# A change to a kernel

A Trainium2 kernel in Tile. Each change is traced through the code before it is run; then its result is given, and at the end why.

## The inputs

From the reference program:

~~~python
kernel_name = 'mk_xattn_ffn_d2_seqx_r4_4a0068'
~~~

The reference program's inputs, by name, type and shape:

~~~text
x: float32 [16, 256, 256]
ctx_1024: float32 [16, 256, 256]
mask_Bx1xSxS2_ik1: int32 [16, 1, 256, 256]
L0_xattn_W_out: float32 [256, 256]
L0_xattn_b_out: float32 [256]
L0_ffn_w1: float32 [1024, 256]
L0_ffn_b1: float32 [1024]
L0_ffn_w2: float32 [256, 1024]
L0_ffn_b2: float32 [256]
L1_xattn_Wq: float32 [256, 256]
L1_xattn_bq: float32 [256]
L1_xattn_Wk: float32 [256, 256]
L1_xattn_bk: float32 [256]
L1_xattn_Wv: float32 [256, 256]
L1_xattn_bv: float32 [256]
L1_xattn_Wo: float32 [256, 256]
L1_xattn_bo: float32 [256]
L1_ffn_Wfc_s: float32 [256, 1024]
L1_ffn_bfc_s: float32 [1024]
L1_ffn_Wproj_s: float32 [1024, 256]
L1_ffn_bproj_s: float32 [256]
L1_ffn_Wr: float32 [256, 8]
L1_ffn_Wfc: float32 [8, 256, 1024]
L1_ffn_bfc: float32 [8, 1024]
L1_ffn_Wproj: float32 [8, 1024, 256]
L1_ffn_bproj: float32 [8, 256]
~~~

## The kernel

This version passes the check below. Parts that the changes do not touch are left out, as marked.

~~~python
from contextlib import ExitStack
import concourse.bass as bass
import concourse.tile as tile
from concourse import bass_isa, mybir
from concourse._compat import with_exitstack
from concourse.masks import make_identity
F32 = mybir.dt.float32
BF16 = mybir.dt.bfloat16
I32 = mybir.dt.int32
U32 = mybir.dt.uint32
AF = mybir.ActivationFunctionType
ALU = mybir.AluOpType
AX = mybir.AxisListType
PSUM = bass.MemoryType.PSUM
DRAM = bass.MemoryType.DRAM
P = 128
LN_EPS = 1e-5
Q_EPS = 1e-8
MAGIC = 12582912.0
MASKED = -(2.0**62) * 1.359375
@with_exitstack
def tile_kernel(ctx: ExitStack, tc: tile.TileContext, io: dict, out: bass.AP):
    nc = tc.nc
    x_d, ctx_d, mask_d = io["x"], io["ctx_1024"], io["mask_Bx1xSxS2_ik1"]
    B, S, D = x_d.shape
    H, HD = 16, 16
    DC = D // P
    QT = S // P
    NT = B * QT
    F = io["L0_ffn_w1"].shape[0]
    FC = F // P
    NE = io["L1_ffn_Wr"].shape[1]
    TB = 4
    NB = NT // TB
    BPB = TB // QT
    TOPK = 6
    scale = 1.0 / float(D) ** 0.5
    big = ctx.enter_context(tc.tile_pool(name="big", bufs=1))
    const = ctx.enter_context(tc.tile_pool(name="const", bufs=1))
    small = ctx.enter_context(tc.tile_pool(name="small", bufs=4))
    until_moe = ctx.enter_context(ExitStack())
    early = until_moe.enter_context(tc.tile_pool(name="early", bufs=1, side="right"))
    kx = until_moe.enter_context(tc.tile_pool(name="kx", bufs=3, side="right"))
    dram = ctx.enter_context(tc.tile_pool(name="dram", bufs=1, space=DRAM))
    x = big.tile([P, NT, D], F32, tag="x", name="x")
    def load_x(b0, b1):
        for b in range(b0, min(b1, B)):
            nc.sync.dma_start(
                x[:, b * QT : (b + 1) * QT, :], x_d[b].rearrange("(t p) d -> p t d", p=P)
            )
    load_x(0, 1)
    ident = const.tile([P, P], F32, name="ident")
    make_identity(nc, ident)
    ones16 = const.tile([P, P], BF16, name="ones16")
    nc.vector.memset(ones16, 1.0)
    ident16 = const.tile([P, P], BF16, name="ident16")
    nc.vector.tensor_copy(ident16, ident)
    ones = const.tile([P, P], F32, name="ones")
    nc.vector.memset(ones, 1.0)
    ST = 256
    MT = (2 * NT * P) // ST + NE - 1
    woutT = early.tile([P, DC, D], F32, name="woutT")
    w1T = early.tile([P, DC, F], BF16, name="w1T")
    w2T = early.tile([P, FC, D], BF16, name="w2T")
    sw1 = early.tile([P, FC], F32, name="sw1")
    def ln_stats(mv, t):
        st = small.tile([P, 6], F32, tag="bn", name=f"bn_{t}")
        nc.vector.bn_stats(st, x[:, t, :])
        nc.vector.bn_aggr(mv[:, t, :], st)
    def ln_rstd(rstd, mv, t0, n, who):
        ve = small.tile([P, n], F32, tag="ve", name=f"ve_{who}_{t0}")
        nc.vector.tensor_scalar(ve, mv[:, t0 : t0 + n, 1], LN_EPS, None, ALU.add)
        sq = small.tile([P, n], F32, tag="sq", name=f"sq_{who}_{t0}")
        nc.scalar.activation(sq, ve, AF.Sqrt)
        r = small.tile([P, n], F32, tag="r0", name=f"r0_{who}_{t0}")
        nc.vector.reciprocal(r, sq)
        u = small.tile([P, n], F32, tag="r1", name=f"r1_{who}_{t0}")
        nc.vector.tensor_mul(u, r, r)
        nc.vector.tensor_mul(u, u, ve)
        nc.vector.tensor_scalar(u, u, -0.5, 1.5, ALU.mult, ALU.add)
        nc.vector.tensor_mul(rstd[:, t0 : t0 + n], r, u)
    def ln_apply(dst, mv, rstd, t):
        nc.vector.tensor_scalar(
            dst, x[:, t, :], mv[:, t, 0:1], rstd[:, t : t + 1], ALU.subtract, ALU.mult
        )
    def new_stats(who):
        mv = const.tile([P, NT, 2], F32, tag="mv_" + who, name="mv_" + who)
        rstd = const.tile([P, NT], F32, tag="rstd_" + who, name="rstd_" + who)
        return mv, rstd
# ... lines 90 to 93 left out
    rmax1 = early.tile([P, NT], F32, name="rmax1")
    wkq = early.tile([P, DC, D], F32, name="wkq")
    wvo = early.tile([P, DC, D], F32, name="wvo")
    bkq = early.tile([P, DC], F32, name="bkq")
    kbq = early.tile([P, DC], F32, name="kbq")
    bvo3 = early.tile([P, D], BF16, name="bvo3")
    csum = early.tile([P, DC, B], F32, name="csum")
    with tc.tile_pool(name="pa", bufs=2) as pa, tc.tile_pool(
        name="ps_w", bufs=3, space=PSUM
    ) as ps_w, tc.tile_pool(name="ps_o", bufs=1, space=PSUM) as ps_o, tc.tile_pool(
        name="ps_m", bufs=1, space=PSUM
    ) as ps_m, tc.manual_schedule(engines={mybir.EngineType.PE}):
        def mtile(shape, name, dtype=F32):
            return ps_m.tile(shape, dtype, tag="m", name=name)
        def columns():
            bt = mtile([P, n_rows], "bt")
            nc.tensor.transpose(bt, brows, ident[:n_rows, :n_rows])
            nc.vector.tensor_copy(bcol, bt)
            yield
        def prep_wout():
            wraw = pa.tile([P, DC, D], F32, tag="wout", bufs=1, name="wout_raw")
            nc.gpsimd.dma_start(wraw, io["L0_xattn_W_out"].rearrange("(c p) d -> p c d", p=P))
            yield
            for ec in range(DC):
                tp = mtile([P, DC, P], f"wo_t{ec}")
                for dc in range(DC):
                    nc.tensor.transpose(tp[:, dc, :], wraw[:, ec, dc * P : (dc + 1) * P], ident)
                nc.scalar.copy(woutT[:, :, ec * P : (ec + 1) * P], tp)
                yield
        def quant_weight(w_d, wT, s, who):
            n_out, n_in = w_d.shape
            oc_n, ic_n = n_out // P, n_in // P
            w = pa.tile([P, oc_n, n_in], F32, tag="wraw", bufs=1, name="w_" + who)
# ... lines 127 to 130 left out
            r = small.tile([P, oc_n], F32, tag="wr" + who, bufs=1, name="r_" + who)
            nc.vector.reciprocal(r, s)
            q = pa.tile([P, oc_n, n_in], BF16, tag="wq", bufs=1, name="q_" + who)
# ... lines 134 to 150 left out
        sw2 = early.tile([P, DC], F32, name="sw2")
        def turned(w, wT, who):
            for ec in range(DC):
                tp = mtile([P, DC, P], f"{who}_t{ec}")
                for c in range(DC):
                    nc.tensor.transpose(tp[:, c, :], w[:, c, ec * P : (ec + 1) * P], ident)
                nc.scalar.copy(wT[:, ec, :], tp.rearrange("p c q -> p (c q)"))
                yield
# ... lines 159 to 184 left out
        def pair_weights():
            wT = [
                pa.tile([P, DC, D], F32, tag="turned", bufs=2, name=f"turned{i}") for i in range(2)
# ... lines 188 to 193 left out
            wvT = pa.tile([P, DC, D], F32, tag="turned", bufs=2, name="turned2")
# ... lines 195 to 197 left out
            for ec in range(DC):
                bvb = pa.tile([P, P], F32, tag="dg", bufs=1, name=f"bvb{ec}")
# ... lines 200 to 203 left out
            left = pa.tile([P, D], F32, tag="bvo", bufs=1, name="bvo")
            nc.vector.tensor_tensor(left, pw, bo_row, ALU.add)
            nc.vector.memset(bvo3, 0.0)
            for i in range(3):
                part = pa.tile([P, D], BF16, tag="bvo_part", bufs=1, name=f"bvo_part{i}")
# ... lines 209 to 213 left out
        def background():
            yield from prep_wout()
            yield from columns()
            yield from quant_weight(io["L0_ffn_w1"], w1T, sw1, "w1")
            yield from quant_weight(io["L0_ffn_w2"], w2T, sw2, "w2")
            yield from pair_weights()
        def stats0(b0, b1):
            t0, t1 = b0 * QT, b1 * QT
            for t in range(t0, t1):
                ln_stats(mv0, t)
            ln_rstd(rstd0, mv0, t0, t1 - t0, "0")
            nc.vector.tensor_scalar(rstd0[:, t0:t1], rstd0[:, t0:t1], scale, None, ALU.mult)
        G = H // 4
        HP = 32
        cxps = [pa.tile([P, QT, H, HP], F32, tag=f"cxp{i}", bufs=1, name=f"cxp{i}") for i in range(4)]
        qps = [pa.tile([P, QT, H, HP], F32, tag=f"qp{i}", bufs=1, name=f"qp{i}") for i in range(2)]
# ... lines 230 to 247 left out
        def clear_slots(j0, j1, after):
            with tc.issue_after(after):
                for j in range(j0, min(j1, MT)):
                    nc.gpsimd.dma_start(
                        xs_d[j * ST : (j + 1) * ST, :].rearrange("(t p) d -> p t d", p=P), zero
                    )
        seqs = {}
        def prep(b):
            cx = pa.tile([P, QT, D], F32, tag="cx", bufs=2, name=f"cx{b}")
            nc.sync.dma_start(cx, ctx_d[b].rearrange("(t p) d -> p t d", p=P))
            mi = pa.tile([P, QT, S], I32, tag="mi", name=f"mi{b}")
# ... lines 259 to 265 left out
            mb = pa.tile([P, QT, S], BF16, tag="mb", bufs=3, name=f"mb{b}")
# ... lines 267 to 278 left out
            kT = pa.tile([P, G, S], F32, tag="kT", bufs=3, name=f"kT{b}")
            qT = pa.tile([P, G, S], F32, tag="qT", name=f"qT{b}")
            mbT = pa.tile([P, QT, S], BF16, tag="mbT", bufs=3, name=f"mbT{b}")
            mx = small.tile([P, QT, H], F32, tag="mx", name=f"mx{b}")
# ... lines 283 to 299 left out
        def largest(b, r):
            pr = seqs[b]
            qt, gp = divmod(r, 2)
            sps = [ps_w.tile([P, 2, 2, S], F32, tag="w", name=f"sp{b}_{r}_{j}") for j in range(2)]
# ... lines 304 to 313 left out
            for j in range(4):
                for g in range(2):
                    h = 4 * (2 * gp + g) + j
                    junk = pa.tile([P, S], BF16, tag="junk", name=f"junk{b}_{r}_{h}")
# ... lines 318 to 327 left out
        def shift(b):
            pr = seqs[b]
            with tc.high_priority():
                nc.vector.tensor_scalar(
                    pr["qp"][:, :, :, HD], pr["mx"], -1.0, None, ALU.mult
                )
            pr["qTa"] = pa.tile([P, G, S], F32, tag="qTa", name=f"qTa{b}")
            turn(pr["qTa"], pr["qp"], 0, f"qTa0_{b}")
            yield
            turn(pr["qTa"], pr["qp"], 2, f"qTa2_{b}")
            yield
        def weights(b, g, pTs):
            pr = seqs[b]
            tps = [ps_w.tile([P, 2, QT, S], F32, tag="w", name=f"st{b}_{g}_{i}") for i in range(2)]
# ... lines 342 to 362 left out
            for i in range(2):
                pT = pa.tile([P, 2, QT, S], F32, tag="pT", bufs=4, name=f"pT{b}_{g}_{i}")
# ... lines 365 to 367 left out
        def values(b, g, pTs):
            pr = seqs[b]
            if g == 0:
                pr["oT"] = pa.tile([P, G, S], F32, tag="oT", name=f"oT{b}")
            if g % 2 == 0:
                pr["o"] = ps_o.tile([P, 2, S], F32, tag="o", name=f"o{b}_{g}")
# ... lines 374 to 385 left out
        def finish(b):
            pr = seqs.pop(b)
            o = pa.tile([P, QT, H, HD], F32, tag="o", name=f"on{b}")
            for t in range(QT):
# ... lines 390 to 396 left out
                ri = small.tile([P, H], F32, tag="ri", name=f"ri{b}_{t}")
# ... lines 398 to 414 left out
            onT = pa.tile([P, DC, QT, P], F32, tag="onT", name=f"onT{b}")
# ... lines 416 to 427 left out
                nc.vector.tensor_tensor(xb, pp, xb, ALU.add)
            for t in range(QT):
                ln_stats(mv1, b * QT + t)
            nc.vector.tensor_reduce(
                rmax1[:, b * QT : (b + 1) * QT], xb, axis=AX.X, op=ALU.max
            )
            yield
        def piece(gen):
            if gen is not None:
                next(gen, None)
        stats0(0, 1)
        first_prep = prep(0)
        piece(first_prep)
        load_x(1, 2)
        stats0(1, 2)
        for _ in first_prep:
            pass
        first_prep = prep(1)
        for r in range(4):
            largest(0, r)
            piece(first_prep)
        piece(first_prep)
        load_x(2, 5)
        vecs = [
            (io["L0_ffn_b1"], FC),
            (io["L0_ffn_b2"], DC),
            (io["L1_xattn_bq"], DC),
            (io["L1_xattn_bk"], DC),
            (io["L1_xattn_bv"], DC),
            (io["L1_ffn_bfc_s"], FC),
        ]
        n_rows = sum(n for _, n in vecs)
        brows = early.tile([n_rows, P], F32, name="brows")
        at, cols = 0, []
        for v_d, n in vecs:
            nc.sync.dma_start(brows[at : at + n, :], v_d.rearrange("(r q) -> r q", q=P))
            cols.append(at)
            at += n
        bcol = const.tile([P, n_rows], F32, name="bcol")
        C_B1, C_B2, C_BQ, C_BK, C_BV, C_BFS = cols
        def row_bcast(name):
            t = early.tile([P, D], F32, name="row_" + name)
            nc.sync.dma_start(t, io[name].partition_broadcast(P))
            return t
        bout_row = row_bcast("L0_xattn_b_out")
        bo_row = row_bcast("L1_xattn_bo")
        def load_w(name, eng):
            t = early.tile([P, DC, D], F32, name="w_" + name)
            eng.dma_start(t, io[name].rearrange("(c p) e -> p c e", p=P))
            return t
        wk = load_w("L1_xattn_Wk", nc.sync)
        wv = load_w("L1_xattn_Wv", nc.sync)
        wq = load_w("L1_xattn_Wq", nc.gpsimd)
        wo = load_w("L1_xattn_Wo", nc.gpsimd)
        wr = early.tile([P, DC, NE], F32, name="wr")
        nc.gpsimd.dma_start(wr, io["L1_ffn_Wr"].rearrange("(c p) e -> p c e", p=P))
        bproj = const.tile([NE + 1, D], F32, name="bproj")
        nc.gpsimd.dma_start(bproj[:NE, :], io["L1_ffn_bproj"])
        nc.gpsimd.dma_start(
            bproj[NE : NE + 1, :], io["L1_ffn_bproj_s"].rearrange("(o d) -> o d", o=1)
        )
        zsel = early.tile([P, 2 * B - 1], F32, name="zsel")
        nc.vector.memset(zsel, 0.0)
        nc.vector.memset(zsel[:, B - 1 : B], 1.0 / D)
        avg = early.tile([B, B], F32, name="avg")
        nc.vector.memset(avg, 1.0 / B)
        iota_l = early.tile([B, S], F32, name="iota_l")
        nc.gpsimd.iota(
            iota_l, pattern=[[1, S]], base=0, channel_multiplier=0, allow_small_or_imprecise_dtypes=True
        )
        iota_j = const.tile([P, MT], F32, name="iota_j")
        nc.gpsimd.iota(
            iota_j, pattern=[[1, MT]], base=0, channel_multiplier=0, allow_small_or_imprecise_dtypes=True
        )
        before = const.tile([P, P], F32, name="before")
        nc.gpsimd.memset(before, 1.0)
        nc.gpsimd.affine_select(
            out=before, in_=before, pattern=[[1, P]], compare_op=ALU.is_gt, fill=0.0, base=0, channel_multiplier=-1
        )
        XW = D + 2
        xs_d = dram.tile([MT * ST, XW], F32, name="xs_d")
        ys_d = dram.tile([2 * (NT * P + ST), D], F32, name="ys_d")
        iota_e = const.tile([P, NE], F32, name="iota_e")
        nc.gpsimd.iota(
            iota_e, pattern=[[1, NE]], base=0, channel_multiplier=0, allow_small_or_imprecise_dtypes=True
        )
        iota_p = const.tile([NE, 1], F32, name="iota_p")
        nc.gpsimd.iota(
            iota_p, pattern=[[0, 1]], base=0, channel_multiplier=1, allow_small_or_imprecise_dtypes=True
        )
        bfc8 = const.tile([NE, F], F32, name="bfc8")
        nc.gpsimd.dma_start(bfc8, io["L1_ffn_bfc"])
        zero = early.tile([P, ST // P, XW], F32, name="zero")
        nc.gpsimd.memset(zero, 0.0)
        nc.gpsimd.iota(
            zero[:, :, 0],
            pattern=[[2 * P, ST // P]],
            base=2 * NT * P,
            channel_multiplier=2,
            allow_small_or_imprecise_dtypes=True,
        )
        rest = background()
        piece(rest)
        stats0(2, 5)
        load_x(5, 9)
        for _ in shift(0):
            pass
        largest(1, 0)
        pend = None
        for b in range(B + 1):
            nxt = prep(b + 2) if b + 2 < B else None
            fin = finish(b - 1) if b > 0 else None
            shf = shift(b + 1) if b + 1 < B else None
            for r in range(4):
                n = 4 * b + r + 5
                jobs = [(nxt, nxt, nxt), (nxt, fin, fin), (nxt, fin, fin), (rest, shf, shf)][r]
                if n < 4 * B:
                    largest(*divmod(n, 4))
                piece(jobs[0])
                if pend is not None:
                    values(*pend)
                piece(jobs[1])
                pend = (b, r, []) if b < B else None
                wts = weights(*pend) if b < B else None
                piece(wts)
                piece(jobs[2])
                piece(wts)
                if r % 2 == 0:
                    piece(rest)
                if r == 0 and b % 4 == 0 and b + 5 < B:
                    stats0(b + 5, min(b + 9, B))
                    load_x(b + 9, b + 13)
        for _ in rest:
            pass
    def all_max(dst, src, who):
        nc.gpsimd.partition_all_reduce(dst, src, P, bass_isa.ReduceOp.max)
    sc = ctx.enter_context(tc.tile_pool(name="sc", bufs=1))
    gp = until_moe.enter_context(tc.tile_pool(name="gp", bufs=1, side="right"))
    cTs = [
        (kx if b < 4 else gp).tile([P, QT * XW], F32, tag=f"cT{b}", bufs=1, name=f"cT{b}")[:, : DC * S].rearrange(
            "p (c s) -> p c s", c=DC
        )
        for b in range(B)
    ]
    EARLY_V = 2
    until_keys = ctx.enter_context(ExitStack())
    gq = until_keys.enter_context(tc.tile_pool(name="gq", bufs=1, side="right"))
    gT = gq.tile([P, B, DC, S], F32, name="gT")
    with tc.tile_pool(name="pb", bufs=2) as pb, tc.tile_pool(
        name="ps_h", bufs=2, space=PSUM
    ) as ps_h, tc.tile_pool(name="ps_b", bufs=2, space=PSUM) as ps_b, tc.tile_pool(
        name="ps_y", bufs=2, space=PSUM
    ) as ps_y:
        ln_rstd(rstd1, mv1, 0, NT, "1")
        g0 = sc.tile([P, NT], F32, name="g0")
        nc.vector.tensor_tensor(g0, rmax1, mv1[:, :, 0], ALU.subtract)
        nc.vector.tensor_mul(g0, g0, rstd1)
        g1 = sc.tile([P, 1], F32, name="g1")
        nc.vector.tensor_reduce(g1, g0, axis=AX.X, op=ALU.max)
        s_in = sc.tile([P, 1], F32, name="s_in")
        all_max(s_in, g1, "in")
        nc.vector.tensor_scalar(s_in, s_in, Q_EPS, 1.0 / 255.0, ALU.max, ALU.mult)
        r_in = sc.tile([P, 1], F32, name="r_in")
        nc.vector.reciprocal(r_in, s_in)
        s1 = sc.tile([P, FC], F32, name="s1")
        nc.vector.tensor_scalar(s1, sw1, s_in, None, ALU.mult)
        bq1 = sc.tile([P, FC], F32, name="bq1")
        nc.vector.reciprocal(bq1, s1)
        nc.vector.tensor_mul(bq1, bq1, bcol[:, C_B1 : C_B1 + FC])
        nc.vector.tensor_scalar(bq1, bq1, MAGIC, MAGIC, ALU.add, ALU.subtract)
        nc.vector.tensor_mul(bq1, bq1, s1)
        rq = sc.tile([P, NT], F32, name="rq")
        nc.vector.tensor_scalar(rq, rstd1, r_in, None, ALU.mult)
        qT = pb.tile([P, DC, NT * P], BF16, tag="qT", bufs=1, name="qT")
        hmax = sc.tile([P, FC, NB], F32, name="hmax")
        def first(blk, ph, fc):
            for c in range(DC):
                nc.tensor.matmul(
                    ph,
                    w1T[:, c, fc * P : (fc + 1) * P],
                    qT[:, c, blk * 512 : (blk + 1) * 512],
                    start=(c == 0),
                    stop=(c == DC - 1),
                )
        def keys1(b):
            cx = kx.tile([P, QT, D], F32, tag="cx", name=f"ck{b}")
            nc.sync.dma_start(cx, ctx_d[b].rearrange("(t p) d -> p t d", p=P))
            tp = ps_b.tile([P, DC, QT, P], F32, tag="b", name=f"ctp{b}")
            for c in range(DC):
                for t in range(QT):
                    nc.tensor.transpose(tp[:, c, t, :], cx[:, t, c * P : (c + 1) * P], ident)
            cT = cTs[b]
            for c in range(DC):
                nc.scalar.activation(
                    cT[:, c, ::-1],
                    tp[:, c].rearrange("p t q -> p (t q)"),
                    AF.Copy,
                    accum_out=csum[:, c, b : b + 1],
                )
            pk = ps_b.tile([P, DC, S], F32, tag="b", name=f"pk{b}")
            for oc in range(DC):
                for ic in range(DC):
                    nc.tensor.matmul(
                        pk[:, oc, :],
                        wkq[:, ic, oc * P : (oc + 1) * P],
                        cT[:, ic, :],
                        start=(ic == 0),
                        stop=(ic == DC - 1),
                    )
            for oc in range(DC):
                nc.scalar.activation(
                    gT[:, b, oc, ::-1], pk[:, oc, :], AF.Identity, bias=bkq[:, oc : oc + 1]
                )
        def values1(b, pool, tag):
            pv = pool.tile([P, QT, D], F32, tag=tag, name=f"pv{b}")
            for t in range(QT):
                nc.tensor.matmul(pv[:, t, :], ones16[:65, :], bvo3[:65, :], start=True, stop=False)
                for c in range(DC):
                    nc.tensor.matmul(
                        pv[:, t, :],
                        cTs[b][:, c, t * P : (t + 1) * P],
                        wvo[:, c, :],
                        start=False,
                        stop=(c == DC - 1),
                    )
            nc.scalar.copy(cTs[b], pv)
        keyed = iter(range(B))
        for _ in range(2):
            keys1(next(keyed))
        for b in range(EARLY_V):
            values1(b, ps_b, "b")
        for blk in range(NB):
            qi = pb.tile([P, TB, D], BF16, tag="qi", name=f"qi{blk}")
            for i in range(TB):
                t = blk * TB + i
                u = pb.tile([P, D], F32, tag="u", bufs=4, name=f"u{t}")
                ln_apply(u, mv1, rq, t)
                nc.vector.tensor_scalar(u, u, MAGIC, MAGIC, ALU.add, ALU.max)
                nc.vector.tensor_scalar(qi[:, i, :], u, MAGIC, 255.0, ALU.subtract, ALU.min)
            for c in range(DC):
                tp = ps_b.tile([P, TB, P], BF16, tag="b", name=f"qtp{blk}_{c}")
                for i in range(TB):
                    nc.tensor.transpose(tp[:, i, :], qi[:, i, c * P : (c + 1) * P], ident16)
                nc.scalar.copy(
                    qT[:, c, blk * 512 : (blk + 1) * 512], tp.rearrange("p i q -> p (i q)")
                )
            for f0 in range(0, FC, 2):
                ph = ps_h.tile([P, 2, 512], F32, tag="h", name=f"ph1_{blk}_{f0}")
                for f in range(2):
                    first(blk, ph[:, f, :], f0 + f)
                nc.vector.tensor_reduce(
                    hmax[:, f0 : f0 + 2, blk], ph, axis=AX.X, op=ALU.max
                )
                if f0 == 2 or (f0 == 6 and blk % 2 == 0):
                    keys1(next(keyed))
        for b in keyed:
            keys1(b)
        m1 = sc.tile([P, FC], F32, name="m1")
        nc.vector.tensor_reduce(m1, hmax, axis=AX.X, op=ALU.max)
        nc.vector.tensor_mul(m1, m1, s1)
        nc.vector.tensor_tensor(m1, m1, bq1, ALU.add)
        m2 = sc.tile([P, 1], F32, name="m2")
        nc.vector.tensor_reduce(m2, m1, axis=AX.X, op=ALU.max)
        s_h = sc.tile([P, 1], F32, name="s_h")
        all_max(s_h, m2, "h")
        nc.vector.tensor_scalar(s_h, s_h, Q_EPS, 1.0 / 255.0, ALU.max, ALU.mult)
        r_h = sc.tile([P, 1], F32, name="r_h")
        nc.vector.reciprocal(r_h, s_h)
        a1 = sc.tile([P, FC], F32, name="a1")
        nc.vector.tensor_scalar(a1, s1, r_h, None, ALU.mult)
        c1 = sc.tile([P, FC], F32, name="c1")
        nc.vector.tensor_scalar(c1, bq1, r_h, None, ALU.mult)
        s2 = sc.tile([P, DC], F32, name="s2")
        nc.vector.tensor_scalar(s2, sw2, s_h, None, ALU.mult)
        bq2 = sc.tile([P, DC], F32, name="bq2")
        nc.vector.reciprocal(bq2, s2)
        nc.vector.tensor_mul(bq2, bq2, bcol[:, C_B2 : C_B2 + DC])
        nc.vector.tensor_scalar(bq2, bq2, MAGIC, MAGIC, ALU.add, ALU.subtract)
        nc.vector.tensor_mul(bq2, bq2, s2)
        def hidden(blk, hq, f0):
            ph = ps_h.tile([P, 2, 512], F32, tag="h", name=f"ph2_{blk}_{f0}")
            for f in range(2):
                fc = f0 + f
                first(blk, ph[:, f, :], fc)
                h32 = pb.tile([P, 512], F32, tag="h32", bufs=4, name=f"h32_{blk}_{fc}")
                nc.scalar.activation(
                    h32,
                    ph[:, f, :],
                    AF.Relu,
                    bias=c1[:, fc : fc + 1],
                    scale=a1[:, fc : fc + 1],
                )
                nc.vector.tensor_scalar(hq[:, fc, :], h32, MAGIC, MAGIC, ALU.add, ALU.subtract)
        def second(blk, hq):
            yT = pb.tile([P, DC, 512], F32, tag="yT", name=f"yT{blk}")
            for c in range(DC):
                py = ps_y.tile([P, 512], F32, tag="y", name=f"py{blk}_{c}")
                for fc in range(FC):
                    nc.tensor.matmul(
                        py,
                        w2T[:, fc, c * P : (c + 1) * P],
                        hq[:, fc, :],
                        start=(fc == 0),
                        stop=(fc == FC - 1),
                    )
                nc.scalar.activation(
                    yT[:, c, :], py, AF.Identity, bias=bq2[:, c : c + 1], scale=s2[:, c : c + 1]
                )
                yield
            for i0 in range(0, TB, 2):
                t = blk * TB + i0
                tp = ps_b.tile([P, 2, D], F32, tag="b", name=f"ytp{blk}_{i0}")
                for i in range(2):
                    for c in range(DC):
                        nc.tensor.transpose(
                            tp[:, i, c * P : (c + 1) * P],
                            yT[:, c, (i0 + i) * P : (i0 + i + 1) * P],
                            ident,
                        )
                nc.vector.tensor_tensor(x[:, t : t + 2, :], tp, x[:, t : t + 2, :], ALU.add)
                for i in range(2):
                    ln_stats(mv2, t + i)
                if i0 + 2 == TB:
                    ln_rstd(rstd2, mv2, blk * TB, TB, "2")
                yield
        pend = None
        for blk in range(NB + 1):
            hq = pb.tile([P, FC, 512], BF16, tag="hq", name=f"hq{blk}") if blk < NB else None
            for f0 in range(0, FC, 2):
                if blk < NB:
                    hidden(blk, hq, f0)
                if pend is not None:
                    next(pend, None)
            pend = second(blk, hq) if blk < NB else None
    sw = ctx.enter_context(tc.tile_pool(name="sw", bufs=1))
    def load_expert(e):
        fc_d = io["L1_ffn_Wfc_s"] if e < 0 else io["L1_ffn_Wfc"][e]
        pj_d = io["L1_ffn_Wproj_s"] if e < 0 else io["L1_ffn_Wproj"][e]
        wf = sw.tile([P, DC, F], F32, tag="wf", name=f"wf{e}")
        nc.sync.dma_start(wf, fc_d.rearrange("(c p) f -> p c f", p=P))
        wp = sw.tile([P, FC, D], F32, tag="wp", name=f"wp{e}")
        nc.sync.dma_start(wp, pj_d.rearrange("(c p) d -> p c d", p=P))
        return wf, wp
    shared_w = load_expert(-1)
    W = S + P
    md = dram.tile([B, P, W], F32, name="md")
    banks = ctx.enter_context(ExitStack())
    ps_c = banks.enter_context(tc.tile_pool(name="ps_c", bufs=3, space=PSUM))
    ps_d = banks.enter_context(tc.tile_pool(name="ps_d", bufs=2, space=PSUM))
    ps_r = banks.enter_context(tc.tile_pool(name="ps_r", bufs=1, space=PSUM))
    pr = ps_r.tile([B, S], F32, tag="r", name="pr")
    with tc.tile_pool(name="pc", bufs=2) as pc:
        def diagonals(b, skew):
            nc.tensor.matmul(
                pr, zsel[:, B - 1 - b : 2 * B - 1 - b], skew, start=(b == 0), stop=(b == B - 1)
            )
        queue = []
        for blk in range(NB):
            xn = pc.tile([P, TB, D], F32, tag="xn", name=f"xn2_{blk}")
            for i in range(TB):
                ln_apply(xn[:, i, :], mv2, rstd2, blk * TB + i)
            q = pc.tile([P, DC, BPB, W], F32, tag="q", name=f"q{blk}")
            for c in range(DC):
                tp = ps_c.tile([P, BPB, QT, P], F32, tag="c", name=f"x2tp{blk}_{c}")
                for i in range(TB):
                    nc.tensor.transpose(
                        tp[:, i // QT, i % QT, :], xn[:, i, c * P : (c + 1) * P], ident
                    )
                nc.vector.tensor_copy(
                    q[:, c, :, :S], tp.rearrange("p b t q -> p b (t q)")
                )
                nc.scalar.copy(q[:, c, :, S:], tp[:, :, 0, :])
            for i in range(BPB):
                b = blk * BPB + i
                pm = ps_d.tile([P, S], F32, tag="d", name=f"pm{b}")
                n = 0
                for j in range(QT):
                    for c in range(DC):
                        nc.tensor.matmul(
                            pm,
                            gT[:, b, c, j * P : (j + 1) * P],
                            q[:, c, i, j * P : j * P + S],
                            start=(n == 0),
                            stop=(n == QT * DC - 1),
                        )
                        n += 1
                m = pc.tile([P, W], F32, tag="m", bufs=3, name=f"m{b}")
                nc.vector.tensor_copy(m[:, :S], pm)
                nc.scalar.copy(m[:, S:], pm[:, :P])
                nc.sync.dma_start(md[b], m)
                skew = pc.tile([P, S], F32, tag="skew", bufs=5, name=f"skew{b}")
                src = md[b]
                nc.sync.dma_start(skew, bass.AP(src.tensor, src.offset, [[W + 1, P], [1, S]]))
                queue.append((b, skew))
            while len(queue) > 3:
                diagonals(*queue.pop(0))
        for args in queue:
            diagonals(*args)
        for b in range(EARLY_V, B):
            values1(b, ps_c, "c")
    until_keys.close()
    with tc.tile_pool(name="pt", bufs=1) as pc:
        r = pc.tile([B, S], F32, tag="r", bufs=1, name="r")
        pk = ps_d.tile([B, 1], F32, tag="d", name="pconst")
        bkb = pc.tile([P, DC, B], F32, name="bkb")
        for c in range(DC):
            nc.vector.tensor_scalar(
                bkb[:, c, :],
                bcol[:, C_BK + c : C_BK + c + 1].to_broadcast([P, B]),
                float(S),
                None,
                ALU.mult,
            )
        for c in range(DC):
            nc.tensor.matmul(
                pk, csum[:, c, :], kbq[:, c : c + 1], start=(c == 0), stop=False
            )
        for c in range(DC):
            nc.tensor.matmul(
                pk,
                bkb[:, c, :],
                bcol[:, C_BQ + c : C_BQ + c + 1],
                start=False,
                stop=(c == DC - 1),
            )
        kconst = pc.tile([B, 1], F32, name="kconst")
        nc.vector.tensor_scalar(kconst, pk, 1.0 / D, None, ALU.mult)
        nc.vector.tensor_scalar(r, pr, kconst, None, ALU.add)
        pm = ps_r.tile([B, S], F32, tag="r", name="pmean")
        nc.tensor.matmul(pm, avg, r, start=True, stop=True)
        mean = pc.tile([B, S], F32, tag="mean", bufs=1, name="mean")
        nc.vector.tensor_copy(mean, pm)
        top = pc.tile([B, 8], F32, tag="top", bufs=1, name="top")
        nc.vector.max(top, mean)
        idx = pc.tile([B, 8], U32, tag="idx", bufs=1, name="idx")
        nc.vector.max_index(idx, top, mean)
        idf = pc.tile([B, 8], F32, tag="idf", bufs=1, name="idf")
        nc.vector.tensor_copy(idf, idx)
        sel = pc.tile([B, S], F32, tag="sel", bufs=1, name="sel")
        nc.vector.tensor_scalar(sel, iota_l, idf[:, 0:1], None, ALU.is_equal)
        for k in range(1, TOPK):
            nc.vector.scalar_tensor_tensor(
                sel, iota_l, idf[:, k : k + 1], sel, ALU.is_equal, ALU.add
            )
        off = pc.tile([B, S], F32, tag="off", bufs=1, name="off")
        nc.vector.tensor_scalar(off, sel, -1.0, 3.0e38, ALU.add, ALU.mult)
        z = pc.tile([B, S], F32, tag="z", bufs=1, name="z")
        nc.vector.tensor_tensor(z, r, off, ALU.add)
        zm = pc.tile([B, 1], F32, tag="zm", bufs=1, name="zm")
        nc.vector.tensor_reduce(zm, z, axis=AX.X, op=ALU.max)
        nc.vector.tensor_scalar(z, z, zm, -1.0e4, ALU.subtract, ALU.max)
        nc.scalar.activation(z, z, AF.Exp)
        zs = pc.tile([B, 1], F32, tag="zs", bufs=1, name="zs")
        nc.vector.tensor_reduce(zs, z, axis=AX.X, op=ALU.add)
        nc.vector.reciprocal(zs, zs)
        cw = pc.tile([B, 2, S], F32, tag="cw", bufs=1, name="cw")
        for i in range(2):
            nc.vector.tensor_scalar(cw[:, i, ::-1], z, zs, None, ALU.mult)
        cd = dram.tile([B, 2 * S], F32, name="cd")
        nc.sync.dma_start(cd, cw.rearrange("b i s -> b (i s)"))
    late = ctx.enter_context(tc.tile_pool(name="late", bufs=1))
    with tc.tile_pool(name="pe", bufs=2) as pc:
        xnT = late.tile([P, DC, NT * P], F32, name="xnT")
        xn3 = []
        plg = ps_r.tile([P, NT, NE], F32, tag="lg", name="plg")
        def delays(b):
            cm = pc.tile([P, QT, S], F32, tag="cm", bufs=3, name=f"cm{b}")
            src = cd[b]
            nc.sync.dma_start(
                cm, bass.AP(src.tensor, src.offset, [[1, P], [P, QT], [1, S]])
            )
            po = ps_d.tile([P, QT, D], F32, tag="d", name=f"po{b}")
            for i in range(QT):
                for t in range(QT):
                    nc.tensor.matmul(
                        po[:, i, :],
                        cm[:, t, i * P : (i + 1) * P],
                        cTs[b][:, t, :],
                        start=(t == 0),
                        stop=(t == QT - 1),
                    )
            xb = x[:, b * QT : (b + 1) * QT, :]
            nc.vector.tensor_tensor(xb, po, xb, ALU.add)
            for t in range(QT):
                ln_stats(mv3, b * QT + t)
        def norm3(blk):
            ln_rstd(rstd3, mv3, blk * TB, TB, "3")
            xn = []
            for b in range(blk * BPB, (blk + 1) * BPB):
                rows = (kx if b < 4 else gp).tile(
                    [P, QT, XW], F32, tag=f"cT{b}", bufs=1, name=f"xn3_{b}"
                )
                nc.gpsimd.iota(
                    rows[:, :, 0],
                    pattern=[[2 * P, QT]],
                    base=2 * P * QT * b,
                    channel_multiplier=2,
                    allow_small_or_imprecise_dtypes=True,
                )
                xn3.append(rows)
                xn += [rows[:, t, 1 : 1 + D] for t in range(QT)]
            for i in range(TB):
                ln_apply(xn[i], mv3, rstd3, blk * TB + i)
            for c in range(DC):
                tp = ps_c.tile([P, TB, P], F32, tag="c", name=f"x3tp{blk}_{c}")
                for i in range(TB):
                    nc.tensor.transpose(tp[:, i, :], xn[i][:, c * P : (c + 1) * P], ident)
                nc.any.tensor_copy(
                    xnT[:, c, blk * 512 : (blk + 1) * 512], tp.rearrange("p i q -> p (i q)")
                )
            for i in range(TB):
                t = blk * TB + i
                for c in range(DC):
                    nc.tensor.matmul(
                        plg[:, t, :],
                        xnT[:, c, t * P : (t + 1) * P],
                        wr[:, c, :],
                        start=(c == 0),
                        stop=(c == DC - 1),
                    )
        for blk in range(NB):
            for i in range(BPB):
                delays(blk * BPB + i)
            if blk > 0:
                norm3(blk - 1)
        norm3(NB - 1)
        lg = sc.tile([P, NT, NE], F32, name="lg")
        nc.vector.tensor_copy(lg, plg)
    banks.close()
    ps_f = ctx.enter_context(tc.tile_pool(name="ps_f", bufs=4, space=PSUM))
    ps_p = ctx.enter_context(tc.tile_pool(name="ps_p", bufs=2, space=PSUM))
    ps_g = ctx.enter_context(tc.tile_pool(name="ps_g", bufs=2, space=PSUM))
    md_ = ctx.enter_context(tc.tile_pool(name="md_", bufs=1))
    gate = md_.tile([P, NT, NE + 1], F32, name="gate")
    l8 = md_.tile([P, NT, 8], F32, name="l8")
    i8 = md_.tile([P, NT, 8], U32, name="i8")
    for t in range(NT):
        nc.vector.max(l8[:, t, :], lg[:, t, :])
        nc.vector.max_index(i8[:, t, :], l8[:, t, :], lg[:, t, :])
    if8 = md_.tile([P, NT, 2], F32, name="if8")
    nc.vector.tensor_copy(if8, i8[:, :, 0:2])
    iob = iota_e.unsqueeze(1).to_broadcast([P, NT, NE])
    hot = [md_.tile([P, NT, NE], F32, name=f"hot{k}") for k in range(2)]
    for k in range(2):
        nc.vector.tensor_tensor(
            hot[k], iob, if8[:, :, k : k + 1].to_broadcast([P, NT, NE]), ALU.is_equal
        )
    both = md_.tile([P, NT, NE], F32, name="both")
    nc.vector.tensor_tensor(both, hot[0], hot[1], ALU.add)
    cur, step = both, 1
    while step < NT:
        nxt = md_.tile([P, NT, NE], F32, tag="scan", bufs=2, name=f"scan{step}")
        nc.vector.tensor_copy(nxt[:, :step, :], cur[:, :step, :])
        nc.vector.tensor_tensor(nxt[:, step:, :], cur[:, step:, :], cur[:, : NT - step, :], ALU.add)
        cur, step = nxt, 2 * step
    rank = md_.tile([P, NT, NE], F32, name="rank")
    nc.vector.tensor_tensor(rank, cur, both, ALU.subtract)
    pq = ps_g.tile([P, 2, NE], F32, tag="g", name="pcount")
    nc.tensor.matmul(pq[:, 0, :], before, cur[:, NT - 1, :], start=True, stop=True)
    nc.tensor.matmul(pq[:, 1, :], ones, cur[:, NT - 1, :], start=True, stop=True)
    cnt = md_.tile([P, 2, NE], F32, name="cnt")
    nc.vector.tensor_copy(cnt, pq)
    nt_e = md_.tile([P, NE], F32, name="nt_e")
    nc.vector.tensor_scalar(nt_e, cnt[:, 1, :], 1.0 / ST, (ST - 1) / 2 / ST, ALU.mult, ALU.add)
    nc.vector.tensor_scalar(nt_e, nt_e, MAGIC, MAGIC, ALU.add, ALU.subtract)
    first_t = md_.tile([P, NE], F32, name="first_t")
    nc.vector.memset(first_t[:, 0:1], 0.0)
    for e in range(1, NE):
        nc.vector.tensor_tensor(
            first_t[:, e : e + 1], first_t[:, e - 1 : e], nt_e[:, e - 1 : e], ALU.add
        )
    off = md_.tile([P, NE], F32, name="off")
    nc.vector.scalar_tensor_tensor(off, first_t, float(ST), cnt[:, 0, :], ALU.mult, ALU.add)
    nc.vector.tensor_tensor(rank, rank, off.unsqueeze(1).to_broadcast([P, NT, NE]), ALU.add)
    slot = md_.tile([P, 2, NT], F32, name="slot")
    pick = md_.tile([P, NT, NE], F32, name="pick")
# ... lines 1004 to 1006 left out
    slot_i = md_.tile([P, 2, NT], U32, name="slot_i")
    nc.vector.tensor_copy(slot_i, slot)
    ge = md_.tile([P, MT, NE], F32, name="ge")
# ... lines 1010 to 1015 left out
    ej = md_.tile([P, MT], F32, name="ej")
    nc.vector.tensor_reduce(ej, ge, axis=AX.X, op=ALU.add)
    nc.vector.tensor_scalar(ej, ej, -1.0, None, ALU.add)
    ei = md_.tile([1, MT], I32, name="ei")
    nc.vector.tensor_copy(ei, ej[0:1, :])
    ed = md_.tile([P, NT], F32, name="ed")
    nc.vector.tensor_tensor(ed, l8[:, :, 1], l8[:, :, 0], ALU.subtract)
    nc.scalar.activation(ed, ed, AF.Exp)
    gw = md_.tile([P, NT, 2], F32, name="gw")
# ... lines 1025 to 1035 left out
    def scatter(t, after):
        if t % QT == 0:
            nc.vector.tensor_copy(xn3[t // QT][:, :, 1 + D], if8[:, t : t + QT, 0])
        for k in range(2):
# ... lines 1040 to 1047 left out
            tc.add_manual_dep(
                ins,
                after.name,
                mybir.DependencyInfo(mybir.DependencyClass.Sync, mybir.DependencyReason.DATA),
                reason="a batch with each unit",
            )
            scatters.append(ins)
    oneT = md_.tile([NE, MT], F32, name="oneT")
    nc.vector.tensor_scalar(oneT, ej[:NE, :], iota_p, None, ALU.is_equal)
    pq = ps_g.tile([P, FC, MT], F32, tag="g", name="pbias")
# ... lines 1058 to 1061 left out
    bsel = md_.tile([P, MT, FC], F32, name="bsel")
    nc.vector.tensor_copy(bsel.rearrange("p j f -> p f j"), pq)
    with tc.tile_pool(name="pd", bufs=2) as pd:
        first_acts = []
        def hidden_part(wf, rhs, bias, name):
            hT = pd.tile([P, FC, ST], F32, tag="hT", bufs=3, name="hT" + name)
            acts = []
            for fc in range(FC):
                ph = ps_f.tile([P, ST], F32, tag="f", name=f"pf{name}_{fc}")
# ... lines 1071 to 1086 left out
        NU = NT * P // ST
        U0 = 11
        gateTs = {}
        def shared_fc(u):
            return hidden_part(
                shared_w[0],
                xnT[:, :, u * ST : (u + 1) * ST],
                bcol[:, C_BFS : C_BFS + FC],
                f"s{u}",
            )
        def gates_turned(u, pool, bufs=2):
            t0 = 2 * u
            tp = ps_g.tile([NE + 1, 2, P], F32, tag="g", name=f"gtp{u}")
            for i in range(2):
                nc.tensor.transpose(tp[:, i, :], gate[:, t0 + i, :], ident)
            gateT = pool.tile([NE + 1, 2, P], F32, tag="gateT", bufs=bufs, name=f"gateT{u}")
            nc.vector.tensor_copy(gateT, tp)
            return gateT
        def shared_proj(u, hT):
# ... lines 1106 to 1108 left out
            po = ps_p.tile([P, 2, D], F32, tag="p", name=f"pps{u}")
# ... lines 1110 to 1120 left out
        def routed_fc(j):
            e = nc.sync.value_load(ei[0:1, j : j + 1], min_val=0, max_val=NE - 1)
            wf = mw.tile([P, DC, F], F32, tag="wf", name=f"wf{j}")
# ... lines 1124 to 1127 left out
            wp = mw.tile([P, FC, D], F32, tag="wp", name=f"wp{j}")
# ... lines 1129 to 1132 left out
            xj = pe.tile([P, 2, XW], F32, tag="xj", bufs=3, name=f"xj{j}")
# ... lines 1134 to 1136 left out
            for other in scatters:
                tc.add_manual_dep(
                    ins,
                    other.name,
                    mybir.DependencyInfo(mybir.DependencyClass.Sync, mybir.DependencyReason.DATA),
                    reason="any scatter may fill this tile",
                )
            tp = ps_g.tile([P, DC, 2, P], F32, tag="g", name=f"xjtp{j}")
# ... lines 1145 to 1147 left out
            xjT = pe.tile([P, DC, ST], F32, tag="xjT", name=f"xjT{j}")
            nc.vector.tensor_copy(xjT, tp.rearrange("p c t q -> p c (t q)"))
            to = pe.tile([P, 2], U32, tag="to", bufs=3, name=f"to{j}")
# ... lines 1151 to 1154 left out
        def routed_proj(j, wp, to, hT):
            po = ps_p.tile([P, 2, D], F32, tag="p", name=f"ppr{j}")
# ... lines 1157 to 1165 left out
            yj = pe.tile([P, 2, D], F32, tag="yj", name=f"yj{j}")
# ... lines 1167 to 1183 left out
        shared_proj(*pend)
        until_moe.close()
        mw = ctx.enter_context(tc.tile_pool(name="mw", bufs=2, side="right"))
        pe = ctx.enter_context(tc.tile_pool(name="pe_", bufs=2, side="right"))
# ... lines 1188 to 1196 left out
        def combine(u):
            t0 = 2 * u
            yg = pe.tile([P, 2, 2 * D], F32, tag="yg", bufs=5, name=f"yg{u}")
# ... lines 1200 to 1215 left out
        def leave(u):
            b, q0 = divmod(2 * u, QT)
            nc.sync.dma_start(
                out[b].rearrange("(t p) d -> p t d", p=P)[:, q0 : q0 + 2, :],
                x[:, 2 * u : 2 * u + 2, :],
            )
# ... lines 1222 to 1236 left out
_INS = [
# ... lines 1238 to 1245 left out
_OUTS = [((16, 256, 256), "float32")]
def kernel(**inputs):
    import numpy as _np
    import concourse.bacc as _bacc
    import concourse.tile as _tile
    from concourse import mybir as _mybir
    from concourse.bass_utils import run_bass_kernel_spmd as _run
    nc = _bacc.Bacc("TRN2", target_bir_lowering=False, num_devices=1)
    arrays, io = {}, {}
    for name in _INS:
        a = _np.ascontiguousarray(inputs[name])
        arrays[f"in_{name}_dram"] = a
        io[name] = nc.dram_tensor(
# ... lines 1259 to 1261 left out
    for i, (shape, dtype) in enumerate(_OUTS):
        dt = _mybir.dt.from_np(_np.dtype(dtype))
        outs.append(nc.dram_tensor(f"out_{i}_dram", shape, dt, kind="ExternalOutput").ap())
# ... lines 1265 to 1270 left out
~~~

## The check

Each version is built for the chip and then run in the instruction-level simulator with its race detector on. The run must end, and the outputs must be finite and agree with the reference within bounds. A version can fail by a data race, a semaphore race, a deadlock, NaN or inf, wrong values, a read of memory that it has not written, or a refusal by the build. The simulator fills memory that was never written with NaN and refuses most reads of bytes that still belong to an earlier tile. Tile gives a tile its slot at its first write; tiles of one tag take their slots in the order in which the code first writes them, while other ready work may be reordered; a deadlock over slots is found when the kernel is built.

## Change 1, to the kernel above

~~~diff
--- before.py
+++ after.py
@@ -569,7 +569,6 @@
         )
         for b in range(B)
     ]
-    EARLY_V = 2
     until_keys = ctx.enter_context(ExitStack())
     gq = until_keys.enter_context(tc.tile_pool(name="gq", bufs=1, side="right"))
     gT = gq.tile([P, B, DC, S], F32, name="gT")
@@ -654,8 +653,9 @@
         keyed = iter(range(B))
         for _ in range(2):
             keys1(next(keyed))
-        for b in range(EARLY_V):
-            values1(b, ps_b, "b")
+        valued = iter(range(B))
+        for _ in range(4):
+            values1(next(valued), ps_b, "b")
         for blk in range(NB):
             qi = pb.tile([P, TB, D], BF16, tag="qi", name=f"qi{blk}")
             for i in range(TB):
@@ -782,6 +782,8 @@
                 pr, zsel[:, B - 1 - b : 2 * B - 1 - b], skew, start=(b == 0), stop=(b == B - 1)
             )
         queue = []
+        for _ in range(3):
+            values1(next(valued), ps_c, "c")
         for blk in range(NB):
             xn = pc.tile([P, TB, D], F32, tag="xn", name=f"xn2_{blk}")
             for i in range(TB):
@@ -821,10 +823,12 @@
                 queue.append((b, skew))
             while len(queue) > 3:
                 diagonals(*queue.pop(0))
+        ordered = ExitStack()
+        ordered.enter_context(tc.manual_schedule(engines={mybir.EngineType.PE}))
+        for _ in range(2):
+            values1(next(valued), ps_c, "c")
         for args in queue:
             diagonals(*args)
-        for b in range(EARLY_V, B):
-            values1(b, ps_c, "c")
     until_keys.close()
     with tc.tile_pool(name="pt", bufs=1) as pc:
         r = pc.tile([B, S], F32, tag="r", bufs=1, name="r")
@@ -855,6 +859,9 @@
         nc.vector.tensor_scalar(r, pr, kconst, None, ALU.add)
         pm = ps_r.tile([B, S], F32, tag="r", name="pmean")
         nc.tensor.matmul(pm, avg, r, start=True, stop=True)
+        for b in valued:
+            values1(b, ps_c, "c")
+        ordered.close()
         mean = pc.tile([B, S], F32, tag="mean", bufs=1, name="mean")
         nc.vector.tensor_copy(mean, pm)
         top = pc.tile([B, 8], F32, tag="top", bufs=1, name="top")
~~~

### Trace

1. The hunks in order.
 - Hunk 1 drops the constant `EARLY_V = 2`.
 - Hunk 2 (FFN block, pools pb/ps_h/ps_b/ps_y) replaces two early `values1(b, ps_b, "b")` calls by four drawn from a new iterator `valued`. It touches PSUM tag "b", `cTs[0..3]`, `wvo`, `bvo3` and `ones16`.
 - Hunk 3 adds three `values1(next(valued), ps_c, "c")` calls before the layer-1 attention block loop: `cTs[4..6]`, PSUM tag "c".
 - Hunk 4 opens `ordered`, a PE manual schedule, adds two more calls on tag "c" (`cTs[7..8]`) before the last `diagonals`, and removes the old loop over `range(EARLY_V, B)`.
 - Hunk 5 puts the remaining calls after the `pmean` matmul, on tag "c" of ps_c, and closes `ordered`.

2. The sizes. The output is (16, 256, 256), so B=16, S=256, D=256. That gives DC=2, QT=2, NT=32, NB=8, BPB=2. `XW = D + 2` is 258, so a `cT` tile holds 516 fp32 per partition, of which `[:, : DC * S]` takes 512. `pv` is [P, 2, 256] fp32, which is 2048 bytes, one bank.

3. How many calls does `valued` give? 4 + 3 + 2 = 9, and `for b in valued` takes 9 to 15, seven more. All 16 batches are covered once, in ascending order, as before. `EARLY_V` has no printed reader left after its two loops are gone. The count closes.

4. Who writes `cTs[b]` before each `values1(b)` reads it? `values1` reads `cTs[b][:, c, t * P : (t + 1) * P]` as the stationary operand, then overwrites the tile with `nc.scalar.copy(cTs[b], pv)`. The writer is `keys1(b)`, in `nc.scalar.activation(cT[:, c, ::-1], ..., AF.Copy, ...)`. The order of the calls on the page is:
 - `for _ in range(2): keys1(next(keyed))` runs `keys1(0)` and `keys1(1)`.
 - `for _ in range(4): values1(next(valued), ps_b, "b")` runs `values1(0)`, `values1(1)`, `values1(2)`, `values1(3)`.
 - Only then does the `blk` loop begin, with `keys1(next(keyed))` at `f0 == 2` of blk 0, which is `keys1(2)`, and at `f0 == 6` of blk 0, which is `keys1(3)` if FC reaches that far.

5. First trips by hand. `values1(0)`: `keys1(0)` has written both c halves of `cTs[0]`, 512 columns reversed, and the matmuls read those. `values1(1)`: the same with `keys1(1)`. Both are sound, and they are exactly the two calls that stood here before.

6. Third trip, `values1(2)`. The first matmul takes `ones16` and `bvo3`, both written. The next takes `cTs[2][:, 0, 0:128]`. Has anything written that tile? It is made by `(kx if b < 4 else gp).tile(..., tag=f"cT{b}", bufs=1, ...)`, with its own tag and single slot. The list comprehension only makes the tile object. The printed writers of `cTs` are `keys1` and the copy at the end of `values1`; the `xn3_` tile under the same tag comes much later, in `norm3`. So at this point in the code tile `cT2` has had no write.

7. Could the tracker order the read after `keys1(2)` anyway? Dependencies follow the order in which the code issues accesses. `values1(2)` comes first, so its read is the earlier access, and the later activation in `keys1(2)` must wait for it as a write after a read. Reordering of ready work cannot turn that into a read after the write. The PE manual schedule of the first attention phase ended with that block, and it would not alter this either.

8. Could older bytes make the read harmless? `kx` was opened at the start under `until_moe`, stays open, and its printed uses are the tag "cx" in `keys1` and these `cT` tags. Tag `cT2` has its own slot; no earlier tile of that tag exists. Memory never written is NaN in the simulator, and the first write in program order is `nc.scalar.copy(cTs[2], pv)`, which needs the matmuls that read the tile. The read therefore meets bytes without a writer. `values1(3)` does the same with `cT3`.

9. What would follow if the read were let through? `keys1(2)` afterwards overwrites `cTs[2]` with the turned context, so the product of `values1(2)` is lost, and no later call repeats it, since `valued` has moved on to 4. `delays(2)` would then multiply with the turned context instead of values. That is a second, later consequence of the same misplacement.

10. Hunk 3, batches 4 to 6. By then the `blk` loop and `for b in keyed: keys1(b)` have run all of `keys1`. `cTs[4..6]` sit in `gp`, open until `until_moe.close()`. ps_c has three one-bank slots for tag "c", equal in shape bytes to `x2tp`. Banks: 3 + 2 + tags r and lg in ps_r, 7 of 8. Nothing wrong here.

11. Hunk 4, the ordered PE queue. `values1(7)`, `values1(8)`, then up to the last queued `diagonals` finish `pr`, whose other matmuls were issued earlier. The skew tiles come from DMAs that depend on earlier matmuls only. No matmul in this order waits for one behind it.

12. Hunk 5. `pmean` waits for `r`, which needs `pr` and `pk`; both are ahead of it on PE. Its tag "r" slot frees when `r` has read `pr`. The seven `values1` calls follow and need only `cTs`, `wvo`, `bvo3`, all still held by `until_moe`, and `ones16` from `const`; `until_keys.close()` releases `gT`, which `values1` does not touch. ps_c stays open until `banks.close()`, and `delays` comes later in the code. Accumulation in each `pv` bank runs one group after another, so the second group's start does not disturb an open one, which agrees with the Trainium skill's PSUM page on `first_mm` clearing bits and not data.

13. Weighing. The later hunks hold on the printed lines. The fault is in hunk 2: four `values1` calls behind two `keys1` calls, so `cT2` and `cT3` are read before any write, on every schedule. It is met before the lost values of step 9. The forecast is a failure as a read of memory never written; a build-time complaint over a tile without a slot is the lesser alternative.

Verdict before the run: it reads memory that it has not written, or goes out of bounds (chance of passing: 3 in 100).

### Result

The version read memory that it had not written, or went out of bounds.

~~~text
RuntimeError: Attempt to read data for sbuf tensor cT2_5547 (id: 1010) accessed memory that's uninitialized
~~~

## Trying a fix

Step 6 found this fault: the refused tile `cT2` is `cTs[2]`, read by `values1(2)` while only `keys1(0)` and `keys1(1)` have been issued. `cT3` has the same fault. The repair has to issue `keys1(2)` and `keys1(3)` before the four early `values1` calls.

~~~diff
--- before.py
+++ after.py
@@ -652,5 +652,5 @@
             nc.scalar.copy(cTs[b], pv)
         keyed = iter(range(B))
-        for _ in range(2):
+        for _ in range(4):
             keys1(next(keyed))
         valued = iter(range(B))
~~~

Each early `values1(b)` now follows `keys1(b)` for b from 0 to 3. The loop draws at most 8 + 4 = 12 more keys, so `next(keyed)` reaches 16 calls and never runs dry. Tags "cx" and "b" cycle in code order as before, and `gT` covers every batch. The remaining risk is the unproven `ordered` schedule, which spans the closing of pool `pc`, and its slots; the orders in steps 11 and 12 make a deadlock there unlikely. Chance of passing: 88 in 100.

The patched version passed the check.

The run confirms that the message is gone and that the whole change passes in the simulator; the patched version was not run on a chip. The patch cures the fault and keeps four early `values1` calls, though the two added `keys1` calls now precede them. "has to issue" is too strong: `keys1(2)` and `keys1(3)` could follow `values1(1)`, or the third and fourth `values1` calls could move behind `for b in keyed:`. No run tested the later hunks alone.

## Why change 1 failed

The rule that decides the case: Tile's dependencies follow the order of the accesses in the code, so a read that comes before any write has no producer. Before the change `EARLY_V = 2` matched the two early `keys1` calls, and the other `values1` calls stood behind all of `keyed`.

A chip would be harmed: the matmuls would read stale bytes, and the later `keys1` call would overwrite the result with the turned context, which `delays` would multiply. No later call makes it good, because `valued` has moved on. The code settles this; not run.

The trace in hindsight. The forecast was right. Step 6 decided it, and step 7 rightly denies that scheduling could restore the order. The count 4 + 3 + 2 + 7 = 16 in step 3 holds. The result settles step 13's open alternative: the read itself was refused, not a tile without a slot. Step 9's lost values for batch 2, and likewise for batch 3, are absent from the patched version. The hunks cleared in steps 10 to 12 stand unchanged there, so the simulator accepts them together with the repair. Step 6 rested on no left-out lines.

To carry over. When a consumer loop is drawn forward from an iterator, count how many items the producer iterator has been advanced at that point. Any item consumed past that count is read before its writer is issued.
